# A change to a kernel

A Trainium2 kernel in Tile. Each change is traced through the code before it is run; then its result is given, and at the end why.

## The inputs

From the reference program:

~~~python
kernel_name = 'mk_sandwich_d1_jaxref_r4_3aec03'
~~~

The reference program's inputs, by name, type and shape:

~~~text
L0_attn_x: float32 [8, 512, 512]
L0_attn_W_DKV: float32 [512, 128]
L0_attn_b_DKV: float32 [128]
L0_attn_W_DQ: float32 [512, 128]
L0_attn_b_DQ: float32 [128]
L0_attn_W_UK: float32 [128, 512]
L0_attn_b_UK: float32 [512]
L0_attn_W_UV: float32 [128, 512]
L0_attn_b_UV: float32 [512]
L0_attn_W_UQ: float32 [128, 512]
L0_attn_b_UQ: float32 [512]
L0_attn_W_KR: float32 [512, 32]
L0_attn_b_KR: float32 [32]
L0_attn_W_QR: float32 [512, 32]
L0_attn_b_QR: float32 [32]
L0_attn_W_O: float32 [512, 512]
L0_attn_b_O: float32 [512]
L0_ffn_router_weight: float32 [16, 512]
L0_ffn_e_bias: float32 [16]
L0_ffn_w_up: float32 [16, 512, 256]
L0_ffn_w_down: float32 [16, 256, 512]
L0_ffn_shared_up: float32 [512, 1024]
L0_ffn_shared_down: float32 [1024, 512]
~~~

## The kernel

This version passes the check below. Parts that the changes do not touch are left out, as marked.

~~~python
import math
from contextlib import ExitStack
import numpy as np
import concourse.bass as bass
import concourse.tile as tile
from concourse import mybir
from concourse.masks import make_identity
from concourse._compat import with_exitstack
F32 = mybir.dt.float32
AF = mybir.ActivationFunctionType
ALU = mybir.AluOpType
AX = mybir.AxisListType
PSUM = bass.MemoryType.PSUM
P = 128
EPS = 1e-5
NUM_HEADS = 16
HEAD_DIM = 32
N_GROUP = 4
TOPK_GROUP = 2
TOP_K = 2
# ... lines 21 to 57 left out
):
    nc = tc.nc
    B, S, D = x.shape
    NE, _, INTER = w_up.shape
    HID = shared_up.shape[1]
    NT = S // P
    NK = D // P
    NI = INTER // P
    NH = HID // P
    NGRP = NUM_HEADS // 4
    SCALE = 1.0 / math.sqrt(HEAD_DIM)
    GSZ = NE // N_GROUP
    HALF = S // 2
    T = B * S
    I32, U32 = mybir.dt.int32, mybir.dt.uint32
    const = ctx.enter_context(tc.tile_pool(name="const", bufs=1))
    small = ctx.enter_context(tc.tile_pool(name="small", bufs=4))
    sh = ctx.enter_context(tc.tile_pool(name="sh", bufs=1))
    ps_s = ctx.enter_context(tc.tile_pool(name="ps_s", bufs=2, space=PSUM))
    ps_o = ctx.enter_context(tc.tile_pool(name="ps_o", bufs=4, space=PSUM))
    dram = ctx.enter_context(tc.tile_pool(name="dram", bufs=1, space=bass.MemoryType.DRAM))
    sb = ctx.enter_context(tc.tile_pool(name="sb", bufs=1))
    until_routed = ExitStack()
    at = until_routed.enter_context(tc.tile_pool(name="at", bufs=1))
    REGION = T + P
    NTILES = (TOP_K * T) // P + NE - 1
    W, NUMBER = D + 2 * NE, D + NE
    table = dram.tile([NE * REGION + P, W], F32, name="table")
    x_rows = dram.tile([T, D], F32, name="x_rows")
    sums = [dram.tile([T + P, D], F32, name=f"sums_{i}") for i in range(2)]
    def load_rows(src, b, name):
        t = sh.tile([P, NT, D], F32, tag="x", name=f"{name}_{b}")
        for i in range(NT):
            nc.sync.dma_start(t[:, i, :], src[b, i * P : (i + 1) * P, :])
        return t
    xs, res = {0: load_rows(x, 0, "x")}, {}
    none = sb.tile([P, W], F32, name="none")
    nc.vector.memset(none, 0.0)
    nc.gpsimd.iota(none[:, NUMBER : NUMBER + 1], pattern=[[0, 1]], base=T, channel_multiplier=1,
                   allow_small_or_imprecise_dtypes=True)
    numbers = sb.tile([P, B * NT], F32, name="numbers")
    nc.gpsimd.iota(numbers, pattern=[[P, B * NT]], base=0, channel_multiplier=1,
                   allow_small_or_imprecise_dtypes=True)
    experts_ = sb.tile([P, NE], F32, name="experts")
    nc.gpsimd.iota(experts_, pattern=[[1, NE]], base=0, channel_multiplier=0,
                   allow_small_or_imprecise_dtypes=True)
    ident = const.tile([P, P], F32, name="ident")
# ... lines 105 to 140 left out
    pe = at.tile([P, S], F32, name="pe")
# ... lines 142 to 144 left out
    wuq, buq = content_weights(w_uq, b_uq, "uq")
    for t in (wuq, buq, wqr, bqr):
        nc.vector.tensor_scalar(t, t, SCALE, None, ALU.mult)
    wuv = at.tile([P, D], F32, name="wuv")
    nc.sync.dma_start(wuv, w_uv)
    buv = at.tile([P, NK], F32, name="buv")
    with nc.allow_non_contiguous_dma(reason="a bias of 2 KB, once"):
        nc.sync.dma_start(buv, b_uv.rearrange("(m p) -> p m", p=P))
    wo = chunked(w_o, "wo", at)
    bo = on_all_partitions(b_o, "bo")
    wr = chunked(w_router_t, "wr", at)
    ebias = on_all_partitions(e_bias, "ebias")
    tri = const.tile([P, NE, NE], F32, name="tri")
    nc.vector.memset(tri, 0.0)
    for i in range(1, NE):
# ... lines 160 to 165 stand in the diff
    nc.vector.memset(ones, 1.0)
    nc.vector.memset(counts[0], 0.0)
    earlier = const.tile([P, P], F32, name="earlier")
    nc.gpsimd.memset(earlier, 1.0)
    nc.gpsimd.affine_select(
        out=earlier, in_=earlier, pattern=[[1, P]], compare_op=ALU.is_gt, fill=0.0,
        base=0, channel_multiplier=-1,
    )
    eR = const.tile([P, NE], F32, name="eR")
    nc.gpsimd.iota(eR, pattern=[[REGION, NE]], base=0, channel_multiplier=0,
                   allow_small_or_imprecise_dtypes=True)
    def norm_stats(rows, name, by_scalar=False):
        n = len(rows)
        mv = small.tile([P, n, 2], F32, tag="mv", name=f"mv_{name}")
        for i, r in enumerate(rows):
            st = small.tile([P, 6], F32, tag="st", name=f"st_{name}_{i}")
            nc.vector.bn_stats(st, r)
            nc.vector.bn_aggr(mv[:, i, :], st)
        rstd = small.tile([P, n], F32, tag="rstd", name=f"rstd_{name}")
        if by_scalar:
            nc.scalar.activation(rstd, mv[:, :, 1], AF.Sqrt, bias=eps_t)
            nc.vector.reciprocal(rstd, rstd)
            return shift(mv, rstd, name)
        var = small.tile([P, n], F32, tag="var", name=f"var_{name}")
        nc.vector.tensor_scalar(var, mv[:, :, 1], EPS, None, ALU.add)
        t = small.tile([P, n], F32, tag="newton", name=f"newton_{name}")
        nc.vector.tensor_scalar(
            t.bitcast(I32), var.bitcast(I32), 1, None, ALU.logical_shift_right
        )
        nc.vector.tensor_scalar(
            rstd.bitcast(I32), t.bitcast(I32), -1.0, float(0x5F3759DF), ALU.mult, ALU.add
        )
        nc.vector.tensor_scalar(var, var, -0.5, None, ALU.mult)
        for _ in range(3):
            nc.vector.tensor_tensor(t, rstd, rstd, ALU.mult)
            nc.vector.tensor_tensor(t, t, var, ALU.mult)
            nc.vector.scalar_tensor_tensor(rstd, t, 1.5, rstd, ALU.add, ALU.mult)
        return shift(mv, rstd, name)
    def shift(mv, rstd, name):
        off = small.tile(list(rstd.shape), F32, tag="off", name=f"off_{name}")
        nc.vector.scalar_tensor_tensor(off, mv[:, :, 0], -1.0, rstd, ALU.mult, ALU.mult)
        return rstd, off
    def normalize(dst, src, rstd, off, i):
        nc.scalar.activation(
            dst, src, AF.Identity, bias=off[:, i : i + 1], scale=rstd[:, i : i + 1]
        )
    def turn_rows(rows, dstT, i, name):
        pt = ps_o.tile([P, NK, P], F32, tag="o", name=f"pt_{name}_{i}")
        for k in range(NK):
            nc.tensor.transpose(pt[:, k, :], rows[:, i, k * P : (k + 1) * P], ident)
        nc.scalar.copy(dstT[:, :, i * P : (i + 1) * P], pt)
    xnT, lat, vs, kq = {}, {}, {}, {}
    def norm_x(b):
        rstd, off = norm_stats([xs[b][:, i, :] for i in range(NT)], f"a{b}")
        for i in range(NT):
            normalize(xs[b][:, i, :], xs[b][:, i, :], rstd, off, i)
    def turn_x(b, i):
        if i == 0:
            xnT[b] = sh.tile([P, NK, S], F32, tag="xT", name=f"xnT_{b}", bufs=3)
        turn_rows(xs[b], xnT[b], i, f"a{b}")
        if i == NT - 1:
            del xs[b]
    def project(b, what):
        w, bias = {"ckv": (wdkv, bdkv), "cq": (wdq, bdq)}[what]
        ps = ps_o.tile([P, S], F32, tag="o", name=f"ps_{what}_{b}")
        for k in range(NK):
            nc.tensor.matmul(
                ps, lhsT=w[:, k, :], rhs=xnT[b][:, k, :], start=(k == 0), stop=(k == NK - 1)
            )
        t = at.tile([P, S], F32, tag=what, name=f"{what}_{b}")
        nc.scalar.activation(t, ps, AF.Identity, bias=bias)
        lat[b, what] = t
    def project_rope(b):
        ps = ps_o.tile([P, S], F32, tag="o", name=f"ps_rope_{b}")
        for k in range(NK):
            for s, w in enumerate((wkr, wkr, wqr, wqr)):
                nc.tensor.matmul(
                    ps[s * HEAD_DIM : (s + 1) * HEAD_DIM, :],
                    lhsT=w[:, k, :],
                    rhs=xnT[b][:, k, :],
                    start=(k == 0),
                    stop=(k == NK - 1),
                )
        half = P // 2
        for i, (what, bias) in enumerate((("kr", bkr), ("qr", bqr))):
# ... lines 251 to 254 left out
    def rope_scores(b, a):
        tiles = []
        for qt in (2 * a, 2 * a + 1):
            ps = ps_o.tile([P, S], F32, tag="o", name=f"ps_rope_{b}_{qt}")
            r0 = qt % 2 * HEAD_DIM
# ... lines 260 to 267 left out
        for qt, ps in zip((2 * a, 2 * a + 1), tiles):
            rope[b, qt] = at.tile([P, S], F32, tag="rope", name=f"rope_{b}_{qt}", bufs=NT)
            nc.scalar.copy(rope[b, qt], ps)
    def values(b, i):
        if i == 0:
            vs[b] = at.tile([P, NT, D], F32, tag="v", name=f"v_{b}")
        ps = ps_o.tile([P, D], F32, tag="o", name=f"ps_v_{b}_{i}")
        nc.tensor.matmul(
            ps, lhsT=lat[b, "ckv"][:, i * P : (i + 1) * P], rhs=wuv, start=True, stop=True
        )
        nc.scalar.copy(vs[b][:, i, :], ps)
    def heads(b, m):
        got = []
        for w, bias, c, tag in (
            (wuk, buk, lat[b, "ckv"], "k"),
            (wuq, buq, lat[b, "cq"], "q"),
        ):
            ps = ps_o.tile([P, S], F32, tag="o", name=f"ps_{tag}_{b}_{m}")
# ... lines 286 to 291 left out
    rope, probs, pTs, ctxs = {}, {}, {}, {}
    def scores(b, g):
        m, qt = divmod(g, NT)
        k, q = kq[b, m]
        tiles = []
        for h in range(4):
            if h % 2 == 0:
                tiles.append(ps_s.tile([P, 2, S], F32, tag="s", name=f"s_{b}_{g}_{h // 2}"))
            r0 = h * HEAD_DIM
# ... lines 301 to 307 left out
        pr = at.tile([P, 4, S], F32, tag="p", name=f"p_{b}_{g}", bufs=2)
        nmax = small.tile([P, 4], F32, tag="nmax", name=f"nmax_{b}_{g}")
        den = small.tile([P, 4], F32, tag="den", name=f"den_{b}_{g}")
        for h in range(4):
            nc.vector.tensor_tensor_reduce(
# ... lines 313 to 315 left out
                scale=-1.0,
# ... lines 317 to 321 left out
            nc.scalar.activation(
# ... lines 323 to 325 left out
                bias=nmax[:, h : h + 1],
                scale=-1.0,
# ... lines 328 to 330 left out
    def keys_first(b, g, a):
        m, qt = divmod(g, NT)
        if qt == 0 and a == 0:
            pTs[b, m] = at.tile([P, 4, NT, S], F32, tag="pT", name=f"pT_{b}_{m}")
        pr, _ = probs[b, g]
        for h in (2 * a, 2 * a + 1):
            pt = ps_o.tile([P, NT, P], F32, tag="o", name=f"pt_{b}_{g}_{h}")
            for c in range(NT):
                nc.tensor.transpose(pt[:, c, :], pr[:, h, c * P : (c + 1) * P], ident)
            to = pTs[b, m][:, h, :, qt * P : (qt + 1) * P]
            if h % 2 == 0:
                nc.vector.tensor_copy(to, pt)
            else:
                nc.scalar.copy(to, pt)
        if a == 1:
            del probs[b, g]
    def divide(b, g):
        pr, den = probs[b, g]
        rden = small.tile([P, 4], F32, tag="rden", name=f"rden_{b}_{g}")
        nc.vector.reciprocal(rden, den)
        for h in range(4):
            nc.gpsimd.tensor_scalar(
                pr[:, h, :], pr[:, h, :], rden[:, h : h + 1], 1.0, ALU.mult, ALU.mult
            )
    def weighted_sum(b, m):
        ps = ps_o.tile([P, S], F32, tag="o", name=f"o_{b}_{m}")
        pT = pTs.pop((b, m))
        for c in range(NT):
            for h in range(4):
                r0 = h * HEAD_DIM
                col = (4 * m + h) * HEAD_DIM
                nc.tensor.matmul(
                    ps[r0 : r0 + HEAD_DIM, :],
                    lhsT=vs[b][:, c, col : col + HEAD_DIM],
                    rhs=pT[:, h, c, :],
                    start=(c == 0),
                    stop=(c == NT - 1),
                )
        ctxs[b, m] = at.tile([P, S], F32, tag="ctx", name=f"ctx_{b}_{m}", bufs=5)
        nc.scalar.activation(ctxs[b, m], ps, AF.Identity, bias=buv[:, m : m + 1])
    ao, xT, sc_, chosen_ = {}, {}, {}, {}
    def project_out(b, i):
        if i == 0:
            ao[b] = at.tile([P, NT, W], F32, tag="ao", name=f"ao_{b}")
# ... lines 375 to 387 stand in the diff
        rstd, off = norm_stats(rows, f"o{b}")
        for i, r in enumerate(rows):
            normalize(r, r, rstd, off, i)
            xb = res[b][:, i, :]
            nc.gpsimd.tensor_tensor(xb, xb, r, ALU.add)
            r0 = b * S + i * P
            nc.sync.dma_start(x_rows[r0 : r0 + P, :], xb)
    def norm_f(b):
        rstd, off = norm_stats([res[b][:, i, :] for i in range(NT)], f"f{b}")
        for i in range(NT):
            normalize(ao[b][:, i, 0:D], res[b][:, i, :], rstd, off, i)
        del res[b]
    def turn_f(b, i):
# ... lines 401 to 406 stand in the diff
        this = values.unsqueeze(3).to_broadcast(shape)
        gt = sb.tile(shape, F32, tag=f"gt{n}", name=f"gt_{name}")
        nc.vector.tensor_tensor(gt, other, this, ALU.is_gt)
        eq = sb.tile(shape, F32, tag=f"eq{n}", name=f"eq_{name}")
        nc.vector.tensor_tensor(eq, other, this, ALU.is_equal)
        before = tri[:, 0:n, 0:n].unsqueeze(1).to_broadcast(shape)
        nc.vector.tensor_tensor(eq, eq, before, ALU.mult)
        nc.vector.tensor_tensor(gt, gt, eq, ALU.add)
        chosen = sb.tile([P, per, n], F32, tag=f"chosen{n}", name=f"chosen_{name}", bufs=2)
# ... lines 416 to 435 stand in the diff
    def groups(b):
        sc = sc_[b]
        s = sb.tile([P, NT, NE], F32, tag="sm", name=f"s_{b}")
        nc.vector.tensor_tensor(s, sc, ebias.unsqueeze(1).to_broadcast([P, NT, NE]), ALU.add)
        assert GSZ == 4
        sg = s.rearrange("p t (g e) -> p (t g) e", e=GSZ)
        two = sb.tile([P, NT * N_GROUP, 6], F32, tag="two", name=f"two_{b}")
        nc.vector.tensor_tensor(two[:, :, 0:3], sg[:, :, 0:3], sg[:, :, 1:4], ALU.add)
        nc.vector.tensor_tensor(two[:, :, 3:5], sg[:, :, 0:2], sg[:, :, 2:4], ALU.add)
        nc.vector.tensor_tensor(two[:, :, 5:6], sg[:, :, 0:1], sg[:, :, 3:4], ALU.add)
        gs = sb.tile([P, NT, N_GROUP], F32, tag="gs", name=f"gs_{b}")
        nc.vector.tensor_reduce(gs.rearrange("p t g -> p (t g)"), two, AX.X, ALU.max)
        gm = top(gs, N_GROUP, TOPK_GROUP, NT, f"g_{b}")
        gmb = gm.rearrange("p t g -> p (t g)").unsqueeze(2).to_broadcast([P, NT * N_GROUP, GSZ])
        nc.vector.tensor_tensor(sg, sg, gmb, ALU.mult)
        nc.vector.tensor_scalar(sg, sg, 0.0, None, ALU.add)
        chosen_[b] = (s, sb.tile([P, NT, NE], F32, tag="chosen", name=f"chosen_{b}"))
    def experts(b):
        s, chosen = chosen_[b]
        best = sb.tile([P, NT, 8], F32, tag="best", name=f"best_{b}")
        where = sb.tile([P, NT, 8], U32, tag="where", name=f"where_{b}")
        for i in range(NT):
            nc.vector.max(best[:, i, :], s[:, i, :])
            nc.vector.max_index(where[:, i, :], best[:, i, :], s[:, i, :])
        nth = sb.tile([P, NT, TOP_K], F32, tag="nth", name=f"nth_{b}")
        nc.vector.tensor_copy(nth, where[:, :, 0:TOP_K])
        shape = [P, NT, NE]
        second = sb.tile(shape, F32, tag="mine", name=f"second_{b}")
        for j, t in enumerate((chosen, second)):
            nc.vector.tensor_tensor(
                t, experts_.unsqueeze(1).to_broadcast(shape),
                nth[:, :, j : j + 1].to_broadcast(shape), ALU.is_equal,
            )
        nc.vector.tensor_tensor(chosen, chosen, second, ALU.add)
    def weights(b):
        chosen = chosen_[b][1]
        comb = ao[b][:, :, D:NUMBER]
        nc.vector.tensor_tensor(comb, chosen, sc_[b], ALU.mult)
        total = sb.tile([P, NT], F32, tag="total", name=f"total_{b}")
        nc.vector.tensor_reduce(total, comb, AX.X, ALU.add)
        nc.vector.tensor_scalar(total, total, 1e-20, None, ALU.add)
        nc.vector.reciprocal(total, total)
        nc.vector.tensor_tensor(
            comb, comb, total.unsqueeze(2).to_broadcast([P, NT, NE]), ALU.mult
        )
        nc.vector.memset(ao[b][:, :, NUMBER + 1 :], 0.0)
        nc.vector.tensor_copy(
            ao[b][:, :, NUMBER : NUMBER + 1], numbers[:, b * NT : (b + 1) * NT].unsqueeze(2)
        )
    def assign(b):
        chosen = chosen_[b][1]
        cum = sb.tile([P, NT + 1, NE], F32, tag="cum", name=f"cum_{b}")
        nc.vector.memset(cum[:, 0, :], 0.0)
        for i in range(NT):
            nc.vector.tensor_tensor(cum[:, i + 1, :], cum[:, i, :], chosen[:, i, :], ALU.add)
        ps = ps_o.tile([P, S], F32, tag="o", name=f"ps_pos_{b}")
        pos = ps[:, 0 : (NT + 1) * NE].rearrange("p (t e) -> p t e", e=NE)
        nc.tensor.matmul(pos, lhsT=ones, rhs=cum, start=True, stop=False)
        nc.tensor.matmul(pos[:, 0:NT, :], lhsT=earlier, rhs=chosen, start=False, stop=True)
# ... lines 495 to 500 stand in the diff
        )
        mine = sb.tile([P, NT, NE], F32, tag="mine", name=f"mine_{b}")
        nc.vector.tensor_tensor(mine, slot, chosen, ALU.mult)
        pl = sb.tile([P, NT, TOP_K], F32, tag="place", name=f"place_{b}")
        total = sb.tile([P, NT], F32, tag="stotal", name=f"stotal_{b}")
        nc.vector.tensor_reduce(total, mine, AX.X, ALU.add)
        nc.vector.tensor_reduce(pl[:, :, 1], mine, AX.X, ALU.max)
        nc.vector.tensor_tensor(pl[:, :, 0], total, pl[:, :, 1], ALU.subtract)
        nc.vector.tensor_copy(slots[b], pl)
    def unordered(put):
        tc.declare_no_dep(put.ins, group="scatter", reason="the scatters write different rows")
        tc.add_to_no_dep_group("scatter", put.ins)
    def scatter(idx, src):
        unordered(
            nc.gpsimd.indirect_dma_start(
                out=table[:, :],
                out_offset=bass.IndirectOffsetOnAxis(ap=idx, axis=0),
# ... lines 518 to 526 left out
    def send(b, i):
        for j in range(TOP_K):
            scatter(slots[b][:, i, j : j + 1], ao[b][:, i, :])
    hT, wsu_, ysum = {}, {}, {}
    def load_wsu(b, a, i):
        if (b, a, i) not in wsu_ and 2 * b + a < 2 * B - LATE:
            wsu = sh.tile([P, NK, INTER], F32, tag="wsu", name=f"wsu_{b}_{a}_{i}", bufs=2)
# ... lines 534 to 536 left out
    def shared_up_chunk(b, a, i, late):
# ... lines 538 to 544 left out
        if i == 0:
            hT[b] = sh.tile([P, NH, HALF], F32, tag="hT", name=f"hT_{b}_{a}")
        if late:
            ps = ps_s.tile([P, 2, S], F32, tag="s", name=f"h_{b}_{a}_{i}")[:, 0, :]
        else:
            ps = ps_o.tile([P, S], F32, tag="o", name=f"h_{b}_{a}_{i}")
# ... lines 551 to 560 left out
    def shared_down_tile(b, a, t, half, finish):
# ... lines 562 to 564 left out
        for i in range(half * NH // 2, (half + 1) * NH // 2):
            nc.tensor.matmul(
                ysum[c],
                lhsT=hT[b][:, i, t * P : (t + 1) * P],
                rhs=wsd[:, i, :],
                start=(i == 0),
                stop=(i == NH - 1),
            )
        if half == 1:
            finish(ysum.pop(c), c)
    def store_shared(ps, c):
        y = sh.tile([P, D], F32, tag="ysh", name=f"ysh_{c}", bufs=2)
        nc.scalar.copy(y, ps)
        nc.sync.dma_start(sums[0][c * P : (c + 1) * P, :], y)
    UP, DOWN = 1.72, 3.43
    def shared_list(k, finish, late=False):
        b, a = divmod(k, 2)
        got = [(UP, lambda i=i: shared_up_chunk(b, a, i, late)) for i in range(NH)]
        got += [
            (DOWN, lambda t=t, i=i: shared_down_tile(b, a, t, i, finish))
            for t in range(NT // 2)
# ... lines 586 to 615 stand in the diff
        first = sb.tile([P, NE], F32, tag="sm", name="first")
# ... lines 617 to 645 stand in the diff
        xg, xgT, hg, share, to = {}, {}, {}, {}, {}
        sets = []
        for i in range(NBUF):
            sets.append((
                rt.tile([P, NK, INTER], F32, name=f"set_up_{i}"),
                rt.tile([P, NI, D], F32, name=f"set_down_{i}"),
            ))
        def fetch_rows(j):
            row = nc.sync.value_load(lists[0:1, 0, j : j + 1], min_val=0, max_val=NE * REGION)
            xg[j] = rt.tile([P, W], F32, tag="xg", name=f"xg_{j}", bufs=4)
            nc.sync.dma_start(xg[j], table[bass.ds(row, P), :])
        def fetch_weights(j):
            e = nc.sync.value_load(lists[0:1, 1, j : j + 1], min_val=0, max_val=NE - 1)
            load = nc.sync.value_load(lists[0:1, 2, j : j + 1], min_val=0, max_val=1)
            wu, wd = sets[j % NBUF]
            nc.sync.dma_start(
                wu, w_up[bass.ds(e, 1)].rearrange("o (c p) i -> p (o c) i", p=P), cond=load
            )
            nc.sync.dma_start(
                wd, w_down[bass.ds(e, 1)].rearrange("o (c p) d -> p (o c) d", p=P), cond=load
# ... lines 666 to 695 left out
        def down(j):
# ... lines 697 to 707 left out
            nc.gpsimd.indirect_dma_start(
                out=sums[j % 2][:, :],
                out_offset=bass.IndirectOffsetOnAxis(ap=to[j], axis=0),
# ... lines 711 to 715 left out
        for j in range(NBUF - 1):
            fetch_weights(j)
        for j in range(AHEAD):
            fetch_rows(j)
        turn(0)
        for j in range(NTILES + 1):
            if j + 1 < NTILES:
                turn(j + 1)
            if j < NTILES:
                up(j)
            if j > 0:
                down(j - 1)
            if j + AHEAD < NTILES:
                fetch_rows(j + AHEAD)
            if j + NBUF - 1 < NTILES:
                fetch_weights(j + NBUF - 1)
            if j % 2 == 1 and beside:
                beside.pop(0)()
    XTILES = 24
    SLOTS, LEAD = 11, 9
    def load_x(c):
        x_[c] = late.tile([P, D], F32, tag="xe", name=f"xe_{c}", bufs=XTILES)
        nc.sync.dma_start(x_[c], x_rows[c * P : (c + 1) * P, :])
    def load_sums(c):
        acc_[c] = end.tile([P, 2, D], F32, tag="end", name=f"end_{c}", bufs=SLOTS)
        for i in range(2):
            nc.sync.dma_start(acc_[c][:, i, :], sums[i][c * P : (c + 1) * P, :])
    def complete(c, shared=None):
        t, xe = acc_.pop(c), x_.pop(c)
        acc = t[:, 0, :]
        nc.vector.tensor_tensor(acc, acc, t[:, 1, :], ALU.add)
        if shared is not None:
            nc.vector.tensor_tensor(acc, acc, shared, ALU.add)
        rstd, off = norm_stats([acc], f"y{c}", True)
        nc.scalar.activation(acc, acc, AF.Identity, bias=off, scale=rstd)
        b, i = divmod(c, NT)
        def put():
            nc.gpsimd.tensor_tensor(xe, xe, acc, ALU.add)
            nc.gpsimd.dma_start(out[b, i * P : (i + 1) * P, :], xe)
        for f in puts:
            f()
        puts[:] = [put]
# ... lines 758 to 764 stand in the diff
        now, e, n = [], b - 1, b + 1
        add = lambda cost, f, *args: now.append((cost, lambda: f(*args)))
        if e >= 0:
            if g in (2, 3):
                for i in (2 * g - 4, 2 * g - 3):
                    add(4 * MM, project_out, e, i)
            if g == 4:
                add(0, residual, e)
            if g == 5:
                add(0, norm_f, e)
            if g == 6:
# ... lines 776 to 782 stand in the diff
            if g == 9:
                add(0, weights, e)
            if g == 10:
                add(0.5, assign, e)
            if g in (11, 12):
                for i in (2 * g - 22, 2 * g - 21):
                    add(0, send, e, i)
        if b < B:
            m, r = divmod(g, NT)
            if g == 0:
                add(MM, rope_scores, b, 1)
            if g == 1:
                for i in range(NT):
                    add(MM, values, b, i)
            if r == 2 and m + 1 < NGRP:
                add(2 * MM, heads, b, m + 1)
        if n < B:
            if g == 6:
                now.append((0, lambda: xs.__setitem__(n, load_rows(x, n, "x"))))
# ... lines 802 to 806 left out
            if g == 11:
                add(4 * MM, project, n, "cq")
            if g == 12:
                add(4 * MM, project, n, "ckv")
            if g == 13:
                add(4 * MM, project_rope, n)
            if g == 14:
                add(2 * MM, heads, n, 0)
            if g == 15:
                add(MM, rope_scores, n, 0)
        return now
    with tc.manual_schedule(engines={mybir.EngineType.PE}):
        norm_x(0)
        for i in range(NT):
            turn_x(0, i)
        for what in ("ckv", "cq"):
            project(0, what)
# ... lines 824 to 865 stand in the diff
        for cost, f in shared_list(k, lambda ps, c: complete(c, ps), True):
            ups += cost == UP
            downs += cost == DOWN
            done = cost == DOWN and downs % 2 == 0
            items.append((f, next(last) if done else None))
            if done or cost == UP and ups % 2 == 0:
                c = next(early, None)
                if c is not None:
                    items.append((lambda c=c: complete(c), c))
    items += [(lambda c=c: complete(c), c) for c in early]
    order = [c for _, c in items if c is not None]
    x_, acc_ = {}, {}
    late = ctx.enter_context(tc.tile_pool(name="late", bufs=1))
    wsu_all = late.tile([P, NK, HID], F32, name="wsu_all")
    until_tail = ExitStack()
    rt = until_tail.enter_context(tc.tile_pool(name="rt", bufs=1))
    with tc.manual_schedule(engines={mybir.EngineType.PE, mybir.EngineType.SP}):
        fetch = [
            lambda: nc.sync.dma_start(wsu_all, shared_up.rearrange("(c p) n -> p c n", p=P))
        ] + [lambda c=c: load_x(c) for c in order[:XTILES]]
        routed(rt, lists, expert, fetch)
        for f in fetch:
            f()
    until_tail.close()
    end = ctx.enter_context(tc.tile_pool(name="end", bufs=1))
    with tc.manual_schedule(engines={mybir.EngineType.PE, mybir.EngineType.SP}):
        n = 0
        for f, c in [(None, None)] * LEAD + items:
            if f is not None:
                f()
            if (f is None or c is not None) and n < len(order):
                if order[n] not in x_:
                    load_x(order[n])
                load_sums(order[n])
                n += 1
        for f in puts:
            f()
# ... lines 903 to 911 left out
def kernel(**inputs):
# ... lines 913 to 916 left out
    def give(name, a):
        arrays[name] = np.ascontiguousarray(a)
        args.append(
            nc.dram_tensor(name, a.shape, mybir.dt.from_np(a.dtype), kind="ExternalInput").ap()
# ... lines 921 to 924 left out
    shape = tuple(inputs["L0_attn_x"].shape)
    give("pe_dram", rope_table(shape[1], HEAD_DIM))
    args.append(nc.dram_tensor("out_0_dram", shape, F32, kind="ExternalOutput").ap())
# ... lines 928 to 931 left out
~~~

## The check

Each version is built for the chip and then run in the instruction-level simulator with its race detector on. The run must end, and the outputs must be finite and agree with the reference within bounds. A version can fail by a data race, a semaphore race, a deadlock, NaN or inf, wrong values, a read of memory that it has not written, or a refusal by the build. The simulator fills memory that was never written with NaN and refuses most reads of bytes that still belong to an earlier tile. Tile gives a tile its slot at its first write; tiles of one tag take their slots in the order in which the code first writes them, while other ready work may be reordered; a deadlock over slots is found when the kernel is built.

## Change 1, to the kernel above

~~~diff
--- before.py
+++ after.py
@@ -160,6 +160,7 @@
         nc.vector.memset(tri[:, i, 0:i], 1.0)
     wsd = chunked(shared_down, "wsd", const)
     nc.sync.dma_start(table[NE * REGION :, :], none)
+    pad_rows = const.tile([P, NE], I32, name="pad_rows")
     slots = [const.tile([P, NT, TOP_K], I32, name=f"slots_{b}") for b in range(B)]
     counts = [const.tile([P, NE], F32, name=f"counts_{i}") for i in range(B + 1)]
     ones = const.tile([P, P], F32, name="ones")
@@ -375,13 +376,7 @@
             res[b] = load_rows(x, b, "res")
         ps = ps_o.tile([P, D], F32, tag="o", name=f"ps_ao_{b}_{i}")
         for c in range(NK):
-            nc.tensor.matmul(
-                ps,
-                lhsT=ctxs[b, c][:, i * P : (i + 1) * P],
-                rhs=wo[:, c, :],
-                start=(c == 0),
-                stop=(c == NK - 1),
-            )
+            out_of_group(ps, b, c, i)
         nc.vector.tensor_tensor(ao[b][:, i, 0:D], ps, bo, ALU.add)
     def residual(b):
         rows = [ao[b][:, i, 0:D] for i in range(NT)]
@@ -401,6 +396,55 @@
         if i == 0:
             xT[b] = sh.tile([P, NK, S], F32, tag="xT", name=f"xT_{b}", bufs=3)
         turn_rows(ao[b], xT[b], i, f"f{b}")
+    def last_sequence(prev, fill):
+        b = B - 1
+        ao[b] = at.tile([P, NT, W], F32, tag="ao", name=f"ao_{b}")
+        xT[b] = sh.tile([P, NK, S], F32, tag="xT", name=f"xT_{b}", bufs=3)
+        acc = []
+        for a in range(NT // 2):
+            acc.append(ps_s.tile([P, 2, S], F32, tag="s", name=f"ps_acc_{a}"))
+            for i in (2 * a, 2 * a + 1):
+                nc.tensor.matmul(
+                    acc[a][:, i % 2, :], lhsT=ones[0:1, :], rhs=bo[0:1, :], start=True, stop=False
+                )
+                for c in range(NK - 1):
+                    out_of_group(acc[a][:, i % 2, :], b, c, i)
+            keys_first(*prev, a)
+        weighted_sum(b, NGRP - 1)
+        for i in range(NT):
+            out_of_group(acc[i // 2][:, i % 2, :], b, NK - 1, i)
+        norms = []
+        for i in range(NT):
+            ps, row, xb = acc[i // 2][:, i % 2, :], ao[b][:, i, 0:D], res[b][:, i, :]
+            normalize(row, ps, *norm_stats([ps], f"o{b}_{i}", True), 0)
+            nc.vector.tensor_tensor(xb, xb, row, ALU.add)
+            r0 = b * S + i * P
+            nc.sync.dma_start(x_rows[r0 : r0 + P, :], xb)
+            normalize(row, xb, *norm_stats([xb], f"f{b}_{i}", True), 0)
+        fill(3.4)
+        for i in range(NT):
+            turn_rows(ao[b], xT[b], i, f"f{b}")
+            if i > 0:
+                logits(b, i - 1)
+            if i < NT - 1:
+                fill(1.7)
+        logits(b, NT - 1)
+        sigmoid(b)
+        groups(b)
+        experts(b)
+        fill(5.1)
+        assign(b)
+        weights(b)
+        for i in range(NT):
+            send(b, i)
+    def out_of_group(ps, b, c, i):
+        nc.tensor.matmul(
+            ps,
+            lhsT=ctxs[b, c][:, i * P : (i + 1) * P],
+            rhs=wo[:, c, :],
+            start=(c == 0 and b < B - 1),
+            stop=(c == NK - 1),
+        )
     def top(values, n, k, per, name):
         shape = [P, per, n, n]
         other = values.unsqueeze(2).to_broadcast(shape)
@@ -416,20 +460,21 @@
         nc.vector.tensor_reduce(chosen, gt, AX.X, ALU.add)
         nc.vector.tensor_scalar(chosen, chosen, float(k), None, ALU.is_lt)
         return chosen
-    def logits(b):
-        ps = ps_o.tile([P, S], F32, tag="o", name=f"ps_r_{b}")
-        pr = ps[:, 0 : NT * NE].rearrange("p (t e) -> p t e", e=NE)
-        for i in range(NT):
-            for k in range(NK):
-                nc.tensor.matmul(
-                    pr[:, i, :],
-                    lhsT=xT[b][:, k, i * P : (i + 1) * P],
-                    rhs=wr[:, k, :],
-                    start=(k == 0),
-                    stop=(k == NK - 1),
-                )
+    def logits(b, i):
+        if i == 0:
+            ps = ps_o.tile([P, S], F32, tag="o", name=f"ps_r_{b}")
+            sc_[b] = ps[:, 0 : NT * NE].rearrange("p (t e) -> p t e", e=NE)
+        for k in range(NK):
+            nc.tensor.matmul(
+                sc_[b][:, i, :],
+                lhsT=xT[b][:, k, i * P : (i + 1) * P],
+                rhs=wr[:, k, :],
+                start=(k == 0),
+                stop=(k == NK - 1),
+            )
+    def sigmoid(b):
         sc = sb.tile([P, NT, NE], F32, tag="sc", name=f"sc_{b}")
-        nc.scalar.activation(sc, pr, AF.Exp, scale=-1.0)
+        nc.scalar.activation(sc, sc_[b], AF.Exp, scale=-1.0)
         nc.vector.tensor_scalar(sc, sc, 1.0, None, ALU.add)
         nc.vector.reciprocal(sc, sc)
         sc_[b] = sc
@@ -495,6 +540,8 @@
         nc.vector.tensor_tensor(counts[b + 1], pos[:, NT, :], counts[b], ALU.add)
         base = sb.tile([P, NE], F32, tag="base", name=f"base_{b}")
         nc.vector.tensor_tensor(base, counts[b], eR, ALU.add)
+        if b == B - 2:
+            nc.vector.tensor_tensor(pad_rows, counts[b + 1], eR, ALU.add)
         slot = sb.tile([P, NT, NE], F32, tag="slot", name=f"slot_{b}")
         nc.vector.tensor_tensor(
             slot, pos[:, 0:NT, :], base.unsqueeze(1).to_broadcast([P, NT, NE]), ALU.add
@@ -586,30 +633,21 @@
             for i in range(2)
         ]
         return got
+    def pads(e):
+        rows = S + P
+        row = nc.sync.value_load(pad_rows[0:1, e : e + 1], min_val=0, max_val=NE * REGION - rows)
+        nc.sync.dma_start(
+            table[bass.ds(row, rows), :].rearrange("(i p) w -> p i w", p=P),
+            none.unsqueeze(1).to_broadcast([P, rows // P, W]),
+        )
     def plan():
         n = counts[B]
-        NQ = T // P
-        steps = sb.tile([P, NTILES + 1], F32, tag="gs", name="steps")
-        nc.gpsimd.iota(steps, pattern=[[1, NTILES + 1]], base=0, channel_multiplier=0,
-                       allow_small_or_imprecise_dtypes=True)
-        pads = sb.tile([P, NE], I32, tag="base", name="pads")
-        nc.vector.tensor_tensor(pads, n, eR, ALU.add)
-        for e in range(NE):
-            queue = nc.sync if e % 2 else nc.scalar
-            row = queue.value_load(pads[0:1, e : e + 1], min_val=0, max_val=NE * REGION - P)
-            unordered(queue.dma_start(table[bass.ds(row, P), :], none))
-        full = sb.tile([P, NE], F32, tag="stotal", name="full")
-        nc.vector.tensor_scalar(full, n, 1.0 / P, None, ALU.mult)
-        big = sb.tile([P, NE, NQ], F32, tag="gt16", name="big")
-        nc.vector.tensor_tensor(
-            big,
-            full.unsqueeze(2).to_broadcast([P, NE, NQ]),
-            steps[:, 0:NQ].unsqueeze(1).to_broadcast([P, NE, NQ]),
-            ALU.is_gt,
-        )
+        t = sb.tile([P, NE], I32, tag="base", name="tiles_i")
+        nc.vector.tensor_scalar(t, n, float(P - 1), None, ALU.add)
+        nc.vector.tensor_scalar(t, t, P.bit_length() - 1, None, ALU.logical_shift_right)
         tiles = sb.tile([P, NE], F32, tag="sc", name="tiles")
-        nc.vector.tensor_reduce(tiles, big, AX.X, ALU.add)
-        ends = sb.tile([P, NE, NE], F32, tag="eq16", name="ends")
+        nc.vector.tensor_copy(tiles, t)
+        ends = sb.tile([P, NE, NE], F32, tag="slot", name="ends")
         nc.vector.tensor_tensor(
             ends, tri[:, 0:NE, 0:NE], tiles.unsqueeze(1).to_broadcast([P, NE, NE]), ALU.mult
         )
@@ -617,29 +655,37 @@
         nc.vector.tensor_reduce(first, ends, AX.X, ALU.add)
         last = sb.tile([P, NE], F32, tag="chosen", name="last")
         nc.vector.tensor_tensor(last, first, tiles, ALU.add)
-        shape = [P, NTILES, NE]
-        at = steps[:, 0:NTILES].unsqueeze(2).to_broadcast(shape)
-        cmp = sh.tile(shape, F32, tag="hT", name="cmp")
-        expert = sb.tile([P, NTILES], F32, tag="cum", name="expert")
-        nc.vector.tensor_tensor(cmp, at, last.unsqueeze(1).to_broadcast(shape), ALU.is_ge)
-        nc.vector.tensor_reduce(expert, cmp, AX.X, ALU.add)
-        begun = sb.tile([P, NTILES], F32, tag="slot", name="begun")
-        nc.vector.tensor_tensor(cmp, at, first.unsqueeze(1).to_broadcast(shape), ALU.is_ge)
-        nc.vector.tensor_tensor(cmp, cmp, first.unsqueeze(1).to_broadcast(shape), ALU.mult)
-        nc.vector.tensor_reduce(begun, cmp, AX.X, ALU.max)
-        row = sb.tile([P, NTILES], F32, tag="mine", name="row")
-        nc.vector.tensor_tensor(row, steps[:, 0:NTILES], begun, ALU.subtract)
-        used = sb.tile([P, NTILES], F32, tag="two", name="used")
-        nc.vector.tensor_scalar(used, expert, float(NE), float(P), ALU.is_lt, ALU.mult)
-        nc.vector.tensor_tensor(row, row, used, ALU.mult)
-        nc.vector.tensor_scalar(used, expert, float(REGION), None, ALU.mult)
+        got = sb.tile([P, 2], F32, tag="stotal", name="got")
+        cmp = sb.tile([P, NE], F32, tag="mine", name="cmp")
+        this = numbers[:, 0:1]
+        nc.vector.tensor_scalar(cmp, last, this, None, ALU.is_le)
+        nc.vector.tensor_reduce(got[:, 0:1], cmp, AX.X, ALU.add)
+        nc.vector.scalar_tensor_tensor(cmp, first, this, first, ALU.is_le, ALU.mult)
+        nc.vector.tensor_reduce(got[:, 1:2], cmp, AX.X, ALU.max)
+        nc.vector.tensor_tensor(got[:, 1:2], this, got[:, 1:2], ALU.subtract)
+        spread = sb.tile([P, 2, P], F32, tag="spread", name="spread")
+        for i in range(2):
+            nc.vector.tensor_scalar(spread[:, i, :], ident, got[:, i : i + 1], None, ALU.mult)
+        ps = ps_o.tile([P, S], F32, tag="o", name="ps_plan")[:, 0 : 2 * P]
+        nc.tensor.matmul(
+            ps, lhsT=ones, rhs=spread.rearrange("p i j -> p (i j)"), start=True, stop=True
+        )
+        expert = sb.tile([P, NTILES], F32, tag="expert", name="expert")
+        nc.vector.tensor_copy(expert, ps[:, 0:NTILES])
         lists = sb.tile([P, 3, NTILES], I32, tag="lists", name="lists")
+        nc.vector.tensor_scalar(lists[:, 1, :], expert, float(NE - 1), None, ALU.min)
         nc.vector.memset(lists[:, 2, 0:NBUF], 1)
         nc.vector.tensor_tensor(
             lists[:, 2, NBUF:], expert[:, NBUF:], expert[:, : NTILES - NBUF], ALU.not_equal
         )
-        nc.vector.tensor_tensor(lists[:, 0, :], row, used, ALU.add)
-        nc.vector.tensor_scalar(lists[:, 1, :], expert, float(NE - 1), None, ALU.min)
+        row = sb.tile([P, NTILES], F32, tag="row", name="row")
+        nc.vector.scalar_tensor_tensor(
+            row, expert, float(NE), ps[:, P : P + NTILES], ALU.is_lt, ALU.mult
+        )
+        nc.vector.tensor_scalar(row, row, float(P), None, ALU.mult)
+        nc.vector.scalar_tensor_tensor(
+            lists[:, 0, :], expert, float(REGION), row, ALU.mult, ALU.add
+        )
         return lists, expert
     NBUF = 3
     def routed(rt, lists, expert, beside):
@@ -758,7 +804,6 @@
     puts = []
     LATE = 3
     BUDGET = 5.0
-    BRIDGE = {4: 14.0, 8: 8.0, 9: 6.0}
     MM = 0.858
     waiting = []
     def beside(b, g):
@@ -776,7 +821,9 @@
                 for i in range(NT):
                     add(0.44, turn_f, e, i)
             if g == 7:
-                add(3.5, logits, e)
+                for i in range(NT):
+                    add(0.9, logits, e, i)
+                add(0, sigmoid, e)
                 add(0, groups, e)
             if g == 8:
                 add(0, experts, e)
@@ -824,42 +871,53 @@
         project_rope(0)
         heads(0, 0)
         rope_scores(0, 0)
+        def fill(room):
+            while waiting and room > 0:
+                cost, f = waiting.pop(0)
+                f()
+                room -= cost
         prev, room = None, 0.0
-        for b in range(B + 1):
+        for b in range(B):
             for g in range(NSTEP):
-                if b == B and g > 12:
-                    continue
-                if b < B:
-                    scores(b, g)
+                scores(b, g)
                 now = beside(b, g)
                 spent = sum(cost for cost, _ in now)
                 at_hand = (b, g // NT - 1) if g >= NT else (b - 1, NGRP - 1)
-                if g % NT == 1 and at_hand in pTs:
-                    weighted_sum(*at_hand)
-                    spent += 4 * MM
-                if prev is not None:
-                    keys_first(*prev, 0)
-                if b < B:
-                    divide(b, g)
-                room = max(room, -1.0) + (BUDGET if b < B else BRIDGE.get(g, 0)) - spent
+                sum_up = g % NT == 1 and at_hand in pTs
+                spent += 4 * MM * sum_up
+                room = min(max(room, -1.0), 1.7) + BUDGET - spent
                 while waiting and room > 0:
                     now.append(waiting.pop(0))
                     room -= now[-1][0]
-                for cost, f in now:
-                    f()
+                if sum_up:
+                    for cost, f in now:
+                        f()
+                    weighted_sum(*at_hand)
+                if prev is not None:
+                    keys_first(*prev, 0)
+                divide(b, g)
+                if not sum_up:
+                    for cost, f in now:
+                        f()
                 if prev is not None:
                     keys_first(*prev, 1)
-                prev = (b, g) if b < B else None
+                prev = b, g
                 if g == 7 and b > 0:
                     for k in (2 * b - 2, 2 * b - 1):
                         if k < 2 * B - LATE:
                             waiting += shared_list(k, store_shared)
                 if b == 0:
                     clear(g)
-        for cost, f in waiting:
-            f()
+                if b == B - 1 and g == 11:
+                    res[b] = load_rows(x, b, "res")
+                if b == B - 1 and g >= 12:
+                    for e in range(4 * g - 48, 4 * g - 44):
+                        pads(e)
+            print("left", b, round(sum(c for c, _ in waiting)), end=" ")
+        last_sequence(prev, fill)
+        lists, expert = plan()
+        fill(1e9)
     until_routed.close()
-    lists, expert = plan()
     early, items, ups, downs = iter(range((2 * B - LATE) * NT // 2)), [], 0, 0
     for k in range(2 * B - LATE, 2 * B):
         last = iter(range(k * NT // 2, (k + 1) * NT // 2))
~~~

### Trace

1. The hunks in order.
- New `pad_rows` [P, NE] I32 in `const`.
- `project_out` calls `out_of_group`; `start` becomes `c == 0 and b < B - 1`.
- `last_sequence` is new: `ps_s` tag "s" (two tiles of two banks), tags "ao" and "xT", then norms, logits, routing and sends.
- `logits` is split by `i`; `sc_[b]` first names a PSUM view, then `sigmoid` replaces it with an SBUF tile.
- `assign` writes `pad_rows` at `b == B - 2`.
- `pads(e)` writes S + P rows of `table` from SP.
- `plan` is rewritten with a matmul `ps_plan`, tag "o", and tags "spread", "expert", "row".
- `BRIDGE` goes; `beside` at g == 7 calls the split logits.
- The main loop runs `range(B)`. On steps with `sum_up`, `now` runs before `weighted_sum`; otherwise it runs after `divide`. The last sequence gets its own call after the loop, and `plan` moves inside the schedule block.

2. `pad_rows` and bounds. With `GSZ == 4` and `N_GROUP = 4`, NE = 16. `assign(B-2)` runs beside step g = 10 of sequence B-1, and `pads` at g = 12..15. The range `4 * g - 48` to `4 * g - 44` gives 0..3, 4..7, 8..11 and 12..15, so each expert appears once. The greatest start row is 15 * REGION + T - S. The declared maximum is 16 * REGION - S - P, which equals 15 * REGION + T - S because REGION = T + P. The access stays inside the table.

3. Can a pad overwrite a sent row? `send(B-2, ...)` runs from `now` at g = 11 and 12, and the `pads` calls are written later in the same iteration. `pads` is a plain DMA outside the "scatter" group, so Tile keeps its dependencies on earlier scatters of `table` and those of later scatters on it. The last sequence's rows then land over the pads, leaving at least P pad rows behind. This closes.

4. Bias through the PE. `ones[0:1, :]` against `bo[0:1, :]` has one contraction row and 512 output columns, one bank, `start=True`. For b = B-1 `out_of_group` has `start` False for all four c, so each adds onto the bias, and c = 3 stops. Each `acc[a][:, i % 2, :]` is its own 2 KiB bank, so no other group's start clears its bits; the Trainium skill's PSUM page gives the bank as the free-dimension extent of the clear. `ctxs[b, 0..2]` exist by g = 13. Nothing wrong here.

5. Split logits. The groups for i = 0..3 share one bank, and each finishes all k before the next starts, so a later clear only touches bits of finished sums. `sigmoid` reads after all four and then rebinds `sc_[b]`. This also holds.

6. The reordered loop. The old body ran `weighted_sum(*at_hand)` first, then `keys_first(*prev, 0)`, `divide`, then `now`. The new body has, under `if sum_up:`, "for cost, f in now: f()" and only then "weighted_sum(*at_hand)". The steps with `g % NT == 1` are 1, 5, 9 and 13, as NSTEP is 16 and NT is 4 by the indices. What does `now` hold at each?
- b = 0, g = 1: `at_hand` is (-1, 3), absent from `pTs`. `sum_up` is False.
- b = 1, g = 1: `at_hand` is (0, 3). `pTs[0, 3]` was made by `keys_first` of (0, 12) and finished by that of (0, 15) in iteration (1, 0). `sum_up` is True, and `now` holds `values(1, 0)` to `values(1, 3)`.
- g = 5: residual or norm work on e; it does not use "v".
- g = 9, 13: in the printed lines `weights`, or `project_rope` of the next sequence, which do not use "v" either.

7. Question: does `values(1, ...)` need something that `weighted_sum(0, 3)` must give up? `values` has "vs[b] = at.tile([P, NT, D], F32, tag="v", name=f"v_{b}")". It passes no `bufs`, and the pool is `tile_pool(name="at", bufs=1)`. So "v" has one slot. `weighted_sum(0, 3)` reads "lhsT=vs[b][:, c, col : col + HEAD_DIM]" with b = 0, that is `v_0`. The slot of `v_0` is therefore released only after that matmul chain. The first write of `v_1` is "nc.scalar.copy(vs[b][:, i, :], ps)" for i = 0, which has to wait for that release.

8. Could the PE pass over the values and reach `weighted_sum`? The block is under `manual_schedule(engines={PE})`, so PE instructions keep the written order: the matmuls of `values(1, 0..3)`, then those of `weighted_sum(0, 3)`. Each values matmul only writes PSUM, so the PE itself need not wait for "v". Count the slots of tag "o", `ps_o` with `bufs=4`:
- `ps_v_1_0` takes one, `ps_v_1_1` the second, `ps_v_1_2` the third, `ps_v_1_3` the fourth, once earlier tiles have drained.
- Each is read only by its ACT copy into `v_1`, and all four copies write `v_1`, which has no slot.
- `weighted_sum(0, 3)` starts with "ps = ps_o.tile([P, S], F32, tag="o", name=f"o_{b}_{m}")", a fifth tile. First writes of one tag keep code order, so it cannot go before the four.

9. The cycle is closed. `o_0_3` waits for one of four `ps_v_1_*`; those wait for copies into `v_1`; `v_1` waits for `v_0`; and `v_0` waits for the matmuls into `o_0_3`. Other waiting work cannot break it, since anything inserted from `waiting` is appended to `now` behind the values, ahead of `weighted_sum`. At b = 1 the list is empty anyway: it is first extended at g == 7 with b > 0. In the old order `weighted_sum(0, 3)` came first and released `v_0` before `v_1` was wanted.

10. Remaining places, briefly. In `plan`, `ps_plan` is 256 columns, one bank. Its scalar_tensor_tensor has one PSUM input, which VectorE allows. `numbers[:, 0:1]` is the partition number 0..127, so the matmul with `ones` spreads got[j] to column j. The tags "gt16" and "eq16" leave `plan` without effect on others. None of this precedes step 9.

11. Weighing. The cycle of step 9 depends on tag counts and a fixed PE order, not on timing, and it arises at the second sequence. Slot assignment happens at build, so the forecast is that the build reports a deadlock over the slots of "v" and "o" before anything runs.

Verdict before the run: it deadlocks (chance of passing: 4 in 100).

### Result

The version deadlocked.

~~~text
DeadlockException: Deadlock detected!
Tile cum_1_3552 (needed by I-3553, InstMemset from kernel.py::533) is waiting for a slot of tag 'cum' of pool 'sb' (bufs=1); all of that tag's slots are held by cum_0_2198.
Tile wsu_0_0_4_2038 (needed by I-2039, InstDMACopy from kernel.py::582) is waiting for a slot of tag 'wsu' of pool 'sh' (bufs=2); all of that tag's slots are held by wsu_0_0_0_2019, wsu_0_0_2_2021.
Tile x_2_1828 (needed by I-1829, InstDMACopy from kernel.py::91) is waiting for a slot of tag 'x' of pool 'sh' (bufs=1); all of that tag's slots are held by res_0_1472.
Tile v_1_1373 (needed by I-1376, InstTensorCopy from kernel.py::279) is waiting for a slot of tag 'v' of pool 'at' (bufs=1); all of that tag's slots are held by v_0_381.
Tile o_0_3_1386 (needed by I-1387, InstMatmult from kernel.py::363) is waiting for a slot of tag 'o' of pool 'ps_o' (bufs=4); all of that tag's slots are held by ps_v_1_0_1374, ps_v_1_1_1377, ps_v_1_2_1380, ps_v_1_3_1383.
If the tiles on a line above must be live at the same time, raise bufs= for their tag or give some of them another tag.
  line 986, in kernel: with tile.TileContext(nc) as tc:
~~~

## Trying a fix

Steps 7 to 9 found this: `v_1` waits for `v_0`, and `o_0_3` waits behind `ps_v_1_0` to `ps_v_1_3` in the four "o" slots. The repair must place `values` after `weighted_sum(b - 1, 3)` at step 1 and before `weighted_sum(b, 0)` at step 5.

~~~diff
--- before.py
+++ after.py
@@ -839,5 +839,5 @@
             if g == 0:
                 add(MM, rope_scores, b, 1)
-            if g == 1:
+            if g == 4:
                 for i in range(NT):
                     add(MM, values, b, i)
~~~

At g == 4 the matmuls that read the previous "v" tile have been issued, so its slot can be released, while the new values are still written before their first reader at g == 5. The new order before `weighted_sum` stays. Neither tile counts nor space grow. Left-out lines, the shared experts' open sums, or a fault in `last_sequence` or `plan` hidden by this deadlock remain the risk. Chance of passing: 85 in 100.

The patched version deadlocked.

~~~text
DeadlockException: Deadlock detected!
Tile wsu_3_1_4_9155 (needed by I-9156, InstDMACopy from kernel.py::582) is waiting for a slot of tag 'wsu' of pool 'sh' (bufs=2); all of that tag's slots are held by wsu_3_1_0_8416, wsu_3_1_2_9006.
Tile xnT_7_8866 (needed by I-8872, InstTensorCopy from kernel.py::217) is waiting for a slot of tag 'xT' of pool 'sh' (bufs=3); all of that tag's slots are held by xT_3_5864, xT_4_7216, xT_5_8581.
Tile cum_7_11164 (needed by I-11165, InstMemset from kernel.py::533) is waiting for a slot of tag 'cum' of pool 'sb' (bufs=1); all of that tag's slots are held by cum_6_10286.
Tile h_3_1_0_9009 (needed by I-9010, InstMatmult from kernel.py::599) is waiting for a slot of tag 'o' of pool 'ps_o' (bufs=4); all of that tag's slots are held by pt_a7_0_8867, pt_a7_1_8873, pt_a7_2_8994, pt_a7_3_9000.
[cut]
~~~

### A second try, on top of the first

The first fault is gone: no line names "v". The one it hid shows; the message is cut. `xnT_7` waits for an "xT" slot; `xT_3`, `xT_4` and `xT_5` hold the three. `pt_a7_0` to `pt_a7_3` hold the four "o" slots until their copies write `xnT_7`, and `h_3_1_0` waits behind them, though it belongs to the last reader list of `xT_3`. The backlog caused this: `min(max(room, -1.0), 1.7)` discards room that the old loop had saved before the first list, and values at g == 4 use room there. A repair must finish list 7's up chunks before `turn_x(7)`, about 8 times 1.72 = 14 units by count of the names. Raising `BUDGET` supplies this and keeps the cap; a fourth "xT" buffer would cost 8 KiB per partition.

~~~diff
--- before.py
+++ after.py
@@ -804,5 +804,5 @@
     puts = []
     LATE = 3
-    BUDGET = 5.0
+    BUDGET = 6.0
     MM = 0.858
     waiting = []
~~~

From (1, 7) to (6, 9) there are about 80 steps. Some are clipped at -1, yet one more unit on the others gives over 50, against the 14 or so needed. Lists 8 and 9 should likewise pass before `xT_7` is written. No tile grows, and an empty `waiting` is harmless. The left-out costs of `turn_x`, the number of up chunks, and a later fault in `last_sequence` or `plan` are the risks. Chance of passing: 77 in 100.

The patched version passed the check.

The pass confirms that `values` at g == 4 and `BUDGET` 6.0 together build and give right values; the first was also run alone and deadlocked over "xT" and "o", the second was not run alone, and the patched version was not run on a chip. It cures both cycles, yet the second only by tuned room. It gives up part of the pacing, and "about 8 times 1.72 = 14 units by count of the names" is no such count: the names show only chunks 0, 2 and 4. NH = 8 follows from the printed `NH = HID // P` and the input of 1024 columns, but the step of `turn_x` was a guess. That 6.0 is enough therefore rests on the run and not on the printed lines. Draining old lists before `turn_x` would state the order.

## Why change 1 failed

The rule comes from the stated check, with the message showing the waits: a tile takes its slot at its first write, after the last use of the tile that held it, and tiles of one tag are first written in code order. The earlier kernel called `weighted_sum(*at_hand)` before running `now`, so the last reader of "v" came before its next writer.

The runs showed a second fault, under the same rule. Tag "xT" has three slots, and a sequence's transposed rows stay live until the last up chunk of its second shared list. Those chunks are taken from `waiting` by room, while `turn_x` comes at a fixed step. The list must therefore be far enough along by that step. The earlier loop had no cap at 1.7, so room from the steps before the first list was still there when `waiting` filled at g == 7 of sequence 1.

The build stops while the instructions are being ordered, so there is no program and nothing reaches a chip.

The trace in hindsight. The forecast of a deadlock over "v" and "o" was right. Step 6 found the swapped order, and steps 7 to 9 decided it. The recount agrees: `waiting` is first extended at g == 7 with b > 0, so it is empty at step 1 of sequence 1.

The trace stopped at this first cycle and did not weigh the cap `min(max(room, -1.0), 1.7)` against the three "xT" slots; the first try's run showed that backlog. The failing version's own run did not reach steps 2 to 5 and 10. The patched version leaves the bias through the PE, the pads and the new `plan` as the change wrote them, and its pass supports those steps as a whole, not each hunk alone. The first cycle needed no left-out line; the size of the backlog, the step of `turn_x` and the up chunks' reads of "xT" did.

To carry over. When a change moves work ahead of the last reader of a tile whose tag has no other slot free, check whether that work first writes the next tile of the tag, and count whether its undrained PSUM tiles fill every slot that the reader needs for its own output. When it also changes how deferred work is paced, count whether the last readers of each rotating tile still come before the step that needs its slot.
